# A change to a kernel

A Trainium2 kernel in Tile. Each change is traced through the code before it is run; then its result is given, and at the end why.

## The inputs

From the reference program:

~~~python
kernel_name = 'mk_conv_preact_d4_conv_nhwc96_2ac7f2'
~~~

The reference program's inputs, by name, type and shape:

~~~text
x: float32 [8, 64, 64, 96]
L0_conv_in_proj_w: float32 [384, 96]
L0_conv_conv_w: float32 [192, 1, 3, 3]
L0_conv_conv_b: float32 [192]
L0_conv_x_proj_weight: float32 [4, 38, 192]
L0_conv_dt_projs_weight: float32 [4, 192, 6]
L0_conv_dt_projs_bias: float32 [4, 192]
L0_conv_A_logs: float32 [768, 16]
L0_conv_Ds: float32 [768]
L0_conv_ln_gamma: float32 [192]
L0_conv_ln_beta: float32 [192]
L0_conv_out_proj_w: float32 [96, 192]
L1_conv_in_proj_w: float32 [384, 96]
L1_conv_conv_w: float32 [192, 1, 3, 3]
L1_conv_conv_b: float32 [192]
L1_conv_x_proj_w: float32 [4, 38, 192]
L1_conv_A_logs: float32 [4, 6]
L1_conv_Ds: float32 [4, 6, 32]
L1_conv_dt_bias: float32 [4, 6]
L1_conv_ln_w: float32 [192]
L1_conv_ln_b: float32 [192]
L1_conv_out_proj_w: float32 [96, 192]
L2_conv_in_proj_w: float32 [384, 96]
L2_conv_conv_w: float32 [192, 1, 3, 3]
L2_conv_conv_b: float32 [192]
L2_conv_x_proj_weight: float32 [4, 38, 192]
L2_conv_dt_projs_weight: float32 [4, 192, 6]
L2_conv_dt_projs_bias: float32 [4, 192]
L2_conv_A_logs: float32 [768, 16]
L2_conv_Ds: float32 [768]
L2_conv_out_norm_w: float32 [192]
L2_conv_out_norm_b: float32 [192]
L2_conv_out_proj_w: float32 [96, 192]
L3_conv_W1: float32 [384, 96]
L3_conv_b1: float32 [384]
L3_conv_W2: float32 [96, 384]
L3_conv_b2: float32 [96]
L3_conv_coef: float32 [384, 3]
~~~

## The kernel

This version passes the check below. Parts that the changes do not touch are left out, as marked.

~~~python
from contextlib import ExitStack
import numpy as np
import concourse.bass as bass
import concourse.tile as tile
from concourse import mybir
from concourse._compat import with_exitstack
F32 = mybir.dt.float32
AF = mybir.ActivationFunctionType
ALU = mybir.AluOpType
PSUM = bass.MemoryType.PSUM
DRAM = bass.MemoryType.DRAM
H = W = 64
L = H * W
DM = 96
NST = 16
RK = 6
XR = RK + 2 * NST
K = 4
LC = 512
NCH = L // LC
PARTS = (-2, -1, 0, 1, 3, 4)
NCG = 6
NSG = 4
Q = 128
NQ = L // Q
HID = 384
C_IN = 0
C_XP = C_IN + 384
C_OUT = C_XP + K * 2 * XR
C_CW = C_OUT + 192
C_CB = C_CW + 18
C_D = C_CB + 2
C_G = C_D + 8
# ... lines 34 to 39 stand in the diff
K_TF = K_ID + 128
K_TB = K_TF + 128
K_UF = K_TB + 128
K_UB = K_UF + 128
# ... lines 44 to 50 stand in the diff
    tc: tile.TileContext,
    x: bass.AP,
    w0: bass.AP,
    dt0: bass.AP,
    dx0: bass.AP,
    a0: bass.AP,
    w1: bass.AP,
    r1: bass.AP,
    w2: bass.AP,
    dt2: bass.AP,
    dx2: bass.AP,
# ... lines 62 to 64 left out
    b3: bass.AP,
    consts: bass.AP,
    out: bass.AP,
):
    nc = tc.nc
    batch = x.shape[0]
    wp = ctx.enter_context(tc.tile_pool(name="weights", bufs=1))
    def resident(name, src, shape):
        t = wp.tile(shape, F32, name=name)
        nc.sync.dma_start(t, src)
        return t
    cst = resident("cst", consts, [128, K_ALL])
    w0s = resident("w0s", w0, [DM, C_ALL])
    a0s = resident("a0s", a0, [128, K * 24])
    w1s = resident("w1s", w1, [DM, C_ALL])
    r1s = resident("r1s", r1.partition_broadcast(128), [128, 48])
    w2s = resident("w2s", w2, [DM, C_ALL])
# ... lines 82 to 88 stand in the diff
    tris = (cst[:, K_TF : K_TF + 128], cst[:, K_TB : K_TB + 128])
    past = (cst[:, K_UF : K_UF + 128], cst[:, K_UB : K_UB + 128])
# ... lines 91 to 100 stand in the diff
        nc.scalar.activation(a, a, AF.Exp)
        nc.vector.tensor_scalar_mul(a, a, -1.0)
    def skip_sum(name, w):
        d = wp.tile([DM, 2], F32, name=name)
        nc.vector.tensor_add(d, w[:, C_D : C_D + 2], w[:, C_D + 2 : C_D + 4])
        nc.vector.tensor_add(d, d, w[:, C_D + 4 : C_D + 6])
        nc.vector.tensor_add(d, d, w[:, C_D + 6 : C_D + 8])
        return d
    dsum = (skip_sum("d0", w0s), skip_sum("d1", w1s), skip_sum("d2", w2s))
    w2t = w3bs[:, : 3 * DM].rearrange("p (m c) -> p m c", m=3)
    b1 = w3bs[:, 3 * DM : 3 * DM + 3]
    coef = w3bs[:, 3 * DM + 3 : 3 * DM + 12].rearrange("p (m j) -> p m j", m=3)
    lin = wp.tile([128, 3], F32, name="lin")
    nc.vector.tensor_mul(lin, coef[:, :, 2], b1)
    nc.vector.tensor_add(lin, lin, coef[:, :, 1])
    b2 = wp.tile([128, DM], F32, name="b2")
    with (
        tc.tile_pool(name="setup", bufs=2) as sp,
        tc.tile_pool(name="setup_ps", bufs=1, space=PSUM) as pp,
    ):
        wdts = []
        for i, (dtw, dtx) in enumerate(((dt0, dx0), (dt2, dx2))):
            left = sp.tile([RK, K * 192], F32, name="left")
            nc.sync.dma_start(left, dtx)
            right = sp.tile([RK, K * 192], F32, name="right")
            nc.sync.dma_start(right, dtw)
            wdt = wp.tile([DM, K, 2, 192], F32, name=f"wdt{i}")
            for k in range(K):
                pw = pp.tile([DM, 2, 192], F32, name="pw", bufs=2)
                for hf in range(2):
                    nc.tensor.matmul(
                        pw[:, hf, :],
                        left[:, k * 192 + hf * 96 : k * 192 + hf * 96 + 96],
                        right[:, k * 192 : k * 192 + 192],
                        start=True,
                        stop=True,
# ... lines 137 to 142 stand in the diff
            nc.vector.tensor_scalar_mul(c0, ones, coef[:, m, 0:1])
            nc.tensor.matmul(pb, c0, w2t[:, m, :], start=(m == 0), stop=(m == 2))
        nc.vector.tensor_add(b2, pb, b3s)
    xp = ctx.enter_context(tc.tile_pool(name="residual", bufs=1, space=DRAM))
    def group_norm(sp, pp, xs, tag):
        stats = sp.tile([DM, 8, 6], F32, name="stats")
        for j in range(8):
            nc.vector.bn_stats(stats[:, j, :], xs[:, j * 512 : (j + 1) * 512])
        mv = sp.tile([DM, 2], F32, name="mv")
        nc.vector.bn_aggr(mv, stats)
        pm = pp.tile([DM, 512], F32, name="pm", tag=tag)
        nc.tensor.matmul(pm[:, 0:1], group, mv[:, 0:1], start=True, stop=True)
        sb = sp.tile([DM, 2], F32, name="sb")
        dev = sp.tile([DM, 1], F32, name="dev")
# ... lines 157 to 162 left out
        nc.scalar.activation(dev, pv[:, 0:1], AF.Sqrt, bias=eps[:DM])
        nc.vector.reciprocal(sb[:, 0:1], dev)
        nc.vector.scalar_tensor_tensor(
            sb[:, 1:2], sb[:, 1:2], -1.0, sb[:, 0:1], ALU.mult, ALU.mult
        )
        return sb
    def load(pool, xd):
        xs = pool.tile([DM, L], F32, name="xs", bufs=1)
        for j in range(4):
            s = slice(j * 1024, (j + 1) * 1024)
            nc.sync.dma_start(xs[:, s], xd[:, s])
        return xs
    def front(sp, xd, w, u):
        with (
            tc.tile_pool(name="front", bufs=2) as fp,
            tc.tile_pool(name="front_ps", bufs=4, space=PSUM) as pp,
        ):
            xs = load(fp, xd)
            sb = group_norm(sp, pp, xs, "pf")
# ... lines 182 to 187 left out
            for j in range(8):
                xn = fp.tile([DM, 512], F32, name="xn")
                nc.gpsimd.tensor_scalar(
                    xn, xs[:, j * 512 : (j + 1) * 512], sb[:, 0:1], sb[:, 1:2], ALU.mult, ALU.add
                )
                for hf in range(2):
# ... lines 194 to 197 left out
                    nc.scalar.copy(
# ... lines 199 to 201 left out
            for hf in range(2):
                acc = u[:, hf, :].rearrange("p (r c) -> p r c", c=64)
                for tap in range(9):
                    src = padv[:, hf, tap // 3 : tap // 3 + 64, tap % 3 : tap % 3 + 64]
                    cw = w[:, C_CW + hf * 9 + tap : C_CW + hf * 9 + tap + 1]
                    if tap == 0:
                        nc.vector.tensor_scalar_mul(acc, src, cw)
                    else:
                        nc.vector.scalar_tensor_tensor(acc, src, cw, acc, ALU.mult, ALU.add)
                nc.scalar.activation(
                    u[:, hf, :], u[:, hf, :], AF.Silu, bias=w[:, C_CB + hf : C_CB + hf + 1]
                )
        return sb
    def back(xd, w, sb, y):
        with (
            tc.tile_pool(name="back", bufs=2) as bp,
            tc.tile_pool(name="back_ps", bufs=2, space=PSUM) as pp,
        ):
            xs = load(bp, xd)
            for j in range(8):
                s = slice(j * 512, (j + 1) * 512)
# ... lines 223 to 233 left out
                nc.scalar.activation(rs, pv, AF.Sqrt, bias=eps[:DM])
                nc.vector.reciprocal(rs, rs)
                for hf in range(2):
                    nc.vector.scalar_tensor_tensor(
                        y[:, hf, s], y[:, hf, s], w[:, C_G + hf : C_G + hf + 1], rs, ALU.mult, ALU.mult
                    )
            for j in range(8):
                s = slice(j * 512, (j + 1) * 512)
                xn = bp.tile([DM, 512], F32, name="xn")
                nc.gpsimd.tensor_scalar(
                    xn, xs[:, s], sb[:, 0:1], sb[:, 1:2], ALU.mult, ALU.add
                )
                sz = bp.tile([DM, 2, 512], F32, name="sz")
                for hf in range(2):
# ... lines 248 to 252 left out
                    nc.vector.scalar_tensor_tensor(
# ... lines 254 to 257 left out
                        ALU.add,
                        ALU.mult,
# ... lines 260 to 270 left out
                nc.sync.dma_start(xd[:, s], xs[:, s])
    def view(t, wh, at, n):
        if not wh:
            return t[:, at : at + n]
        return t.rearrange("p (h w) -> p w h", w=64)[:, at // 64 : (at + n) // 64, :]
    def cut(t, wh):
        return t.rearrange("p (w h) -> p w h", h=64) if wh else t
    def selective_scan(w, wdt, a, u, y):
        xproj = w[:, C_XP : C_XP + K * 2 * XR].rearrange("p (k j r) -> p k j r", k=K, j=2)
# ... lines 280 to 287 left out
        with (
            tc.tile_pool(name="dram", bufs=2, space=DRAM) as dp,
            tc.tile_pool(name="chunk", bufs=2) as cp,
            tc.tile_pool(name="soft", bufs=1) as tp,
            tc.tile_pool(name="scan", bufs=3) as gp,
            tc.tile_pool(name="state", bufs=2) as stp,
            tc.tile_pool(name="p_misc", bufs=1, space=PSUM) as pmp,
            tc.tile_pool(name="p_du", bufs=1, space=PSUM) as pup,
            tc.tile_pool(name="p_da", bufs=3, space=PSUM) as pap,
            tc.tile_pool(name="p_y", bufs=1, space=PSUM) as pyp,
            tc.manual_schedule(),
        ):
            made = {}
            def prepare(i):
                k, c = steps[i]
                wh, at = k % 2 == 1, c * LC
                uv = [view(u[:, hf, :], wh, at, LC) for hf in range(2)]
                m = made[i] = {}
                pb = pmp.tile([128, 2, LC], F32, name="pb", tag="misc")
# ... lines 307 to 315 left out
                bcs = tp.tile([32, LC], F32, name="bcs")
                nc.scalar.copy(bcs, pb[:32, 0, :])
                bcd = dp.tile([32, LC], F32, name="bcd")
# ... lines 319 to 330 left out
                m["bc"] = bc = cp.tile([128, 2 * NSG, LC], F32, name="bc")
                src = bcd.rearrange("(j n) l -> n j l", n=4)
# ... lines 333 to 338 left out
                for hf in range(2):
                    bias = w[:, C_DTB + 2 * k + hf : C_DTB + 2 * k + hf + 1]
# ... lines 341 to 343 left out
                def repeat(hf):
                    nc.sync.dma_start(dd[hf * 96 : hf * 96 + 96], delta[:, hf, :])
                    dx = cp.tile([128, 3, LC], F32, name="dx", bufs=3)
                    src = dd[hf * 96 : hf * 96 + 96].rearrange("(q c) l -> c q l", c=32)
                    for n in range(4):
                        nc.sync.dma_start(dx[32 * n : 32 * n + 32], src)
                    m["dx"].append(dx)
                repeat(0)
                yield
                m["du"] = du = tp.tile([DM, 2, LC], F32, name="du")
                for hf in range(2):
                    nc.gpsimd.tensor_mul(
                        cut(du[:, hf, :], wh), cut(delta[:, hf, :], wh), uv[hf]
# ... lines 357 to 359 left out
                m["du2"] = du2 = cp.tile([128, 2, LC], F32, name="du2")
                for n in range(4):
                    nc.sync.dma_start(du2[32 * n : 32 * n + 32], dud)
                yield
                repeat(1)
            def spread(t):
                m, hf = made[t // units], t % units // NSG
                m["pu"] = pu = pup.tile([128, 2, LC], F32, name="pu")
                for q in range(2):
                    rows = slice(32 * q, 32 * q + 32)
                    nc.tensor.matmul(
                        pu[:, q, :], sel[rows, :], m["du"][rows, hf, :], start=True, stop=True
                    )
            def decays(t):
                m, (k, _) = made[t // units], steps[t // units]
                hf, g = t % units // NSG, t % NSG
                m["da", t] = []
                for q in range(3):
                    da = pap.tile([128, LC], F32, name="da")
                    at = 3 * hf + q
                    nc.scalar.activation(
                        da, m["dx"][hf][:, q, :], AF.Exp, scale=av4[:, k, at, g : g + 1]
                    )
                    m["da", t].append(da)
            def with_b(t):
                m, g = made[t // units], t % NSG
                db = gp.tile([128, 2, LC], F32, name="db", bufs=2)
                nc.vector.tensor_mul(
                    db, m["pu"], m["bc"][:, g : g + 1, :].to_broadcast([128, 2, LC])
                )
                m["db", t] = db
            def with_b2(t):
                m, hf, g = made[t // units], t % units // NSG, t % NSG
                db = gp.tile([128, LC], F32, name="db2")
                nc.gpsimd.tensor_mul(db, m["du2"][:, hf, :], m["bc"][:, g, :])
                m["db2", t] = db
            def total_y(t):
                m, hf, g = made[t // units], t % units // NSG, t % NSG
                hc = m.pop(("hc", t))
                if g == 0:
                    sums.append((pyp.tile([DM, LC], F32, name="py"), hf, steps[t // units]))
                for q in range(3):
                    nc.tensor.matmul(
                        sums[-1][0][32 * q : 32 * q + 32, :],
# ... lines 404 to 408 left out
            def add_y():
                py, hf, (k, c) = sums.pop(0)
                yv = view(y[:, hf, :], k % 2 == 1, c * LC, LC)
                nc.vector.tensor_add(yv, yv, cut(py, k % 2 == 1))
            parts = {}
            for i in range(len(steps)):
                for n, at in enumerate(PARTS):
                    parts.setdefault(units * (i - 1) + at, []).append(i)
            going = {}
            def prepare_parts(t):
                for i in parts.get(t, ()):
                    if i not in going:
                        going[i] = prepare(i)
                    next(going[i], None)
# ... lines 423 to 425 left out
            decays(0)
# ... lines 427 to 429 left out
            state = None
            sums = []
            for t in range(total):
# ... lines 433 to 438 left out
                last = 0 if rev else LC - 1
                way = slice(None, None, -1) if rev else slice(None)
                if j == 0:
                    before, state = state, stp.tile([128, 3 * units], F32, name="state")
                if t + 1 < total:
                    decays(t + 1)
# ... lines 445 to 448 left out
                das, db, db2 = m.pop(("da", t)), m.pop(("db", t)), m.pop(("db2", t))
                for q in range(3):
                    at = 3 * j + q
                    init = 0.0 if first else before[:, at : at + 1]
                    nc.vector.tensor_tensor_scan(
# ... lines 454 to 457 left out
                        ALU.mult,
                        ALU.add,
                    )
                nc.scalar.copy(state[:, 3 * j : 3 * j + 3], h[:, :, last])
                if t > NSG and g == 1:
                    add_y()
                hc = gp.tile([128, 3, LC], F32, name="hc", bufs=2)
                nc.gpsimd.tensor_mul(
                    hc, h, m["bc"][:, NSG + g : NSG + g + 1, :].to_broadcast([128, 3, LC])
                )
                if t + 2 < total:
                    with_b2(t + 2)
                if t > 0:
                    total_y(t - 1)
                m["hc", t] = hc
                prepare_parts(t)
            total_y(total - 1)
# ... lines 475 to 650 stand in the diff
            sb = front(lp, xd, w, u)
            y = lp.tile([DM, 2, L], F32, name="y")
            for hf in range(2):
                nc.gpsimd.tensor_scalar_mul(y[:, hf, :], u[:, hf, :], d[:, hf : hf + 1])
            scan(u, y)
            back(xd, w, sb, y)
    def spectral_layer(xd, dst):
        with tc.tile_pool(name="spec", bufs=1) as lp, tc.tile_pool(name="spec2", bufs=2) as sp:
            xs = load(lp, xd)
            xn = lp.tile([DM, L], F32, name="xn")
            xt = lp.tile([64, 64, DM], F32, name="xt", tag="turn")
            x1 = lp.tile([64, 128, DM], F32, name="x1")
            g = lp.tile([128, 128, DM], F32, name="g")
            with tc.tile_pool(name="ps0", bufs=4, space=PSUM) as pp:
                sb = group_norm(lp, pp, xs, "t")
                for j in range(8):
                    s = slice(j * 512, (j + 1) * 512)
                    nc.gpsimd.tensor_scalar(
                        xn[:, s], xs[:, s], sb[:, 0:1], sb[:, 1:2], ALU.mult, ALU.add
                    )
                for h0 in range(0, 64, 4):
                    pt = pp.tile([64, 4, DM], F32, name="pt", tag="t")
                    for i in range(4):
                        nc.tensor.transpose(
                            pt[:, i, :], xn[:, (h0 + i) * 64 : (h0 + i) * 64 + 64], ident[:DM, :DM]
                        )
                    nc.vector.tensor_copy(xt[:, h0 : h0 + 4, :], pt)
                for c0 in range(0, DM, 4):
                    pt = pp.tile([64, 4, 128], F32, name="pt", tag="t")
                    for i in range(4):
                        nc.tensor.matmul(pt[:, i, :], xt[:, :, c0 + i], up, start=True, stop=True)
                    dv = x1[:, :, c0 : c0 + 4].rearrange("p w c -> p c w")
                    if c0 % 8:
                        nc.scalar.copy(dv, pt)
                    else:
                        nc.vector.tensor_copy(dv, pt)
            with (
                tc.tile_pool(name="ps1", bufs=2, space=PSUM) as pp,
                tc.tile_pool(name="ps3", bufs=3, space=PSUM) as ph,
            ):
                for w0_ in range(0, 128, 4):
# ... lines 692 to 694 left out
                    x2 = sp.tile([DM, 4 * 128], F32, name="x2")
                    nc.scalar.copy(x2, p2.rearrange("p a b -> p (a b)"))
                    f = sp.tile([128, 3, 4 * 128], F32, name="f")
                    for m in range(3):
# ... lines 699 to 702 left out
                        nc.scalar.activation(
# ... lines 704 to 706 left out
                            scale=coef[:, m, 2:3],
                            bias=lin[:, m : m + 1],
                        )
                        nc.vector.scalar_tensor_tensor(
                            f[:, m, :], p3, b1[:, m : m + 1], f[:, m, :], ALU.add, ALU.mult
# ... lines 712 to 722 left out
                    nc.vector.tensor_add(
                        g[:, w0_ : w0_ + 4, :], p4, b2.unsqueeze(1).to_broadcast([128, 4, DM])
                    )
            with tc.tile_pool(name="ps2", bufs=3, space=PSUM) as pp:
                g2 = lp.tile([128, 64, DM], F32, name="g2", tag="turn")
                for c0 in range(0, DM, 8):
# ... lines 729 to 732 left out
                    if c0 % 16:
                        nc.scalar.copy(dv, p5)
                    else:
                        nc.vector.tensor_copy(dv, p5)
                for h0 in range(0, 64, 4):
# ... lines 738 to 740 left out
                    for i in range(4):
                        nc.tensor.transpose(
                            p7[:, i, :], xs[:, (h0 + i) * 64 : (h0 + i) * 64 + 64], ident[:DM, :DM]
                        )
                    res = sp.tile([64, 4, DM], F32, name="res")
                    nc.scalar.copy(res, p7)
                    nc.vector.tensor_add(res, res, p6)
                    nc.sync.dma_start(dst[:, h0 : h0 + 4, :], res)
    for b in range(batch):
        xd = xp.tile([DM, L], F32, name="xd")
        with (
            tc.tile_pool(name="load", bufs=1) as lp,
            tc.tile_pool(name="load_ps", bufs=2, space=PSUM) as pp,
        ):
            src = x[b : b + 1].rearrange("b h w c -> (b h w) c")
            src = src.rearrange("(t p) c -> p t c", p=128)
            tok = lp.tile([128, 32, DM], F32, name="tok")
            for j in range(4):
                eng = nc.sync if j % 2 == 0 else nc.scalar
                eng.dma_start(tok[:, j * 8 : j * 8 + 8, :], src[:, j * 8 : j * 8 + 8, :])
            for j in range(8):
                pt = pp.tile([DM, 4, 128], F32, name="pt")
                for i in range(4):
                    nc.tensor.transpose(pt[:, i, :], tok[:, 4 * j + i, :], ident)
                xs = lp.tile([DM, 512], F32, name="xs", bufs=2)
                nc.vector.tensor_copy(xs, pt.rearrange("p a b -> p (a b)"))
                nc.sync.dma_start(xd[:, j * 512 : (j + 1) * 512], xs)
        mamba_layer(xd, w0s, dsum[0], lambda u, y: selective_scan(w0s, wdts[0], a0s, u, y))
        mamba_layer(xd, w1s, dsum[1], lambda u, y: chunked_scan(w1s, u, y))
        mamba_layer(xd, w2s, dsum[2], lambda u, y: selective_scan(w2s, wdts[1], a2s, u, y))
        dst = out[b : b + 1].rearrange("b h w c -> (b h) w c").rearrange("h w c -> w h c")
        spectral_layer(xd, dst)
def _constants():
    c = np.zeros((128, K_ALL), np.float64)
    m = np.arange(128)
    r, s = m[:, None], m[None, :]
    c[:DM, K_SEL : K_SEL + 128] = r[:DM] % 32 == s % 32
    c[:, K_RED : K_RED + 32] = r % 32 == s[:, :32]
    c[:, K_ID : K_ID + 128] = r == s
    c[:, K_TF : K_TF + 128] = r <= s
# ... lines 781 to 786 stand in the diff
    keep_dn = np.where(f < 32, 1.0, np.where(f == 32, 0.5, 0.0))
    wave = np.cos(2 * np.pi * (m[:, None, None] * (m[None, :, None] - m[None, None, :]) % 128) / 128)
    low_up = np.einsum("k,kij->ij", keep_up, wave) / 128
    low_dn = np.einsum("k,kij->ij", keep_dn, wave) / 128
    c[:64, K_UP : K_UP + 128] = 2 * low_up[:, ::2].T
    c[:, K_DN : K_DN + 64] = low_dn[::2, :].T
    return c.astype(np.float32)
def _halves(v):
    v = np.asarray(v)
    lead = v.shape[:-1]
    v = v.reshape(*lead, 2, DM)
    return np.moveaxis(v, -1, 0).reshape(DM, -1)
def _pack(in_proj, conv_w, conv_b, x_proj, ds, gamma, beta, out_proj, dt_bias=None):
    xproj = np.asarray(x_proj).reshape(K, XR, 2, DM).transpose(3, 0, 2, 1).reshape(DM, -1)
    conv = np.asarray(conv_w).reshape(2, DM, 9).transpose(1, 0, 2).reshape(DM, -1)
    parts = [
        np.asarray(in_proj).T,
        xproj,
        np.asarray(out_proj).reshape(DM, 2, DM).transpose(2, 1, 0).reshape(DM, -1),
        conv,
        _halves(conv_b),
        _halves(np.asarray(ds).reshape(K, 192)),
        _halves(gamma),
        _halves(beta),
        np.zeros((DM, 8), np.float32) if dt_bias is None else _halves(dt_bias),
    ]
    return np.ascontiguousarray(np.concatenate(parts, axis=1))
def _arrays(inputs):
    i = {k: np.asarray(v) for k, v in inputs.items()}
    def selective(p, gamma, beta):
# ... lines 817 to 827 left out
        dtw = np.ascontiguousarray(i[p + "dt_projs_weight"].transpose(2, 0, 1).reshape(RK, K * 192))
        dtx = np.ascontiguousarray(
            i[p + "x_proj_weight"][:, :RK].transpose(1, 0, 2).reshape(RK, K * 192)
        )
        a = i[p + "A_logs"].reshape(K, NCG, 32, NSG, 4).transpose(4, 2, 0, 1, 3)
        return w, dtw, dtx, np.ascontiguousarray(a.reshape(128, K * 24))
# ... lines 834 to 846 left out
    r1 = np.concatenate([i[p + "dt_bias"].reshape(-1), i[p + "A_logs"].reshape(-1)])
    p = "L3_conv_"
    w3b = np.concatenate(
# ... lines 850 to 856 left out
    return {
# ... lines 858 to 868 left out
        "w3a": np.ascontiguousarray(i[p + "W1"].T),
        "w3b": np.ascontiguousarray(w3b),
        "b3": i[p + "b2"],
        "consts": _constants(),
    }
def kernel(**inputs):
# ... lines 875 to 878 left out
    for name, a in _arrays(inputs).items():
        a = np.ascontiguousarray(a)
        arrays[f"in_{name}_dram"] = a
        args.append(
            nc.dram_tensor(
# ... lines 884 to 886 left out
    shape = np.asarray(inputs["x"]).shape
    args.append(nc.dram_tensor("out_0_dram", shape, F32, kind="ExternalOutput").ap())
# ... lines 889 to 892 left out
~~~

## The check

Each version is built for the chip and then run in the instruction-level simulator with its race detector on. The run must end, and the outputs must be finite and agree with the reference within bounds. A version can fail by a data race, a semaphore race, a deadlock, NaN or inf, wrong values, a read of memory that it has not written, or a refusal by the build. The simulator fills memory that was never written with NaN and refuses most reads of bytes that still belong to an earlier tile. Tile gives a tile its slot at its first write; tiles of one tag take their slots in the order in which the code first writes them, while other ready work may be reordered; a deadlock over slots is found when the kernel is built. The race detector takes semaphore waits and drains, with what follows from them, as order. Queue order serves between TensorE's matmuls and transposes, except in the row-tile case below; on another engine it does not order a compute instruction's write after an earlier compute instruction's read, whatever the distance. It also counts as data races, when nothing orders them, two engines on one PSUM bank and 32-partition quadrant, reads included; two matmuls from different row tiles of one tiling mode into one bank and quadrant; and two Pool instructions in which different Q7 cores both read or both write the same 16 partitions, the cores being counted from each operand's start partition. A wait on an engine's compute instruction covers its earlier compute instructions. Most reads of SBUF or PSUM bytes last written under another tensor's name are refused, padding included.

## Change 1, to the kernel above

~~~diff
--- before.py
+++ after.py
@@ -34,6 +34,7 @@
 C_B = C_G + 2
 C_DTB = C_B + 2
 C_ALL = C_DTB + 8
+LWC = 6 * RK + 2
 K_SEL = 0
 K_RED = K_SEL + 128
 K_ID = K_RED + 32
@@ -44,7 +45,11 @@
 K_GRP = K_UB + 128
 K_UP = K_GRP + 96
 K_DN = K_UP + 128
-K_ALL = K_DN + 64
+K_LW = K_DN + 64
+K_DIA = K_LW + 2 * LWC
+K_S6 = K_DIA + 6
+K_BLK = K_S6 + 4 * 96
+K_ALL = K_BLK + 192
 @with_exitstack
 def tile_vision_stack(
     ctx: ExitStack,
@@ -82,7 +87,6 @@
     a2s = resident("a2s", a2, [128, K * 24])
     w3as = resident("w3as", w3a, [DM, HID])
     w3bs = resident("w3bs", w3b, [128, 3 * DM + 12])
-    b3s = resident("b3s", b3.partition_broadcast(128), [128, DM])
     sel = cst[:DM, K_SEL:K_RED]
     red = cst[:, K_RED:K_ID]
     ident = cst[:, K_ID : K_ID + 128]
@@ -91,10 +95,12 @@
     group = cst[:DM, K_GRP : K_GRP + 96]
     up = cst[:64, K_UP : K_UP + 128]
     down = cst[:, K_DN : K_DN + 64]
+    lw_fixed = cst[:, K_LW : K_LW + 2 * LWC].rearrange("p (i r) -> p i r", i=2)
+    heads = cst[:, K_DIA : K_DIA + RK]
+    sel6 = cst[:, K_S6 : K_S6 + 4 * 96].rearrange("p (j m) -> p j m", j=4)
+    block = cst[:DM, K_BLK : K_BLK + 192]
     eps = wp.tile([128, 1], F32, name="eps")
     nc.vector.memset(eps, 1e-5)
-    ones = wp.tile([128, 128], F32, name="ones")
-    nc.vector.memset(ones, 1.0)
     avg = wp.tile([DM, DM], F32, name="avg")
     nc.vector.memset(avg, 1.0 / 192)
     for a in (a0s, a2s, r1s[:, 24:48]):
@@ -137,6 +143,10 @@
                     )
                 nc.vector.tensor_copy(wdt[:, k, :, :], pw)
             wdts.append(wdt)
+        ones = sp.tile([128, 128], F32, name="ones", bufs=1)
+        nc.vector.memset(ones, 1.0)
+        b3s = sp.tile([128, DM], F32, name="b3s", bufs=1)
+        nc.sync.dma_start(b3s, b3.partition_broadcast(128))
         pb = pp.tile([128, DM], F32, name="pb")
         for m in range(3):
             c0 = sp.tile([128, 128], F32, name="c0")
@@ -475,176 +485,299 @@
             add_y()
     def chunked_scan(w, u, y):
         xproj = w[:, C_XP : C_XP + K * 2 * XR].rearrange("p (k j r) -> p k j r", k=K, j=2)
-        for o in range(2):
-            with (
-                tc.tile_pool(name="order", bufs=1) as op,
-                tc.tile_pool(name="chunk1", bufs=2) as cp,
-                tc.tile_pool(name="state1", bufs=3) as stp,
-            ):
-                xt = op.tile([128, NQ, 192], F32, name="xt")
-                xd = op.tile([128, NQ, 2, XR], F32, name="xd")
-                dt = op.tile([128, NQ, 2, RK], F32, name="dt")
-                dt_a = op.tile([128, NQ, 2, RK], F32, name="dt_a")
-                e_cum = op.tile([128, NQ, 2, RK], F32, name="e_cum")
-                d_end = op.tile([128, NQ, 2, RK], F32, name="d_end")
-                e_all = op.tile([128, NQ, 2, RK], F32, name="e_all")
-                t1 = op.tile([128, NQ, 2, RK], F32, name="t1")
-                with (
-                    tc.tile_pool(name="pt", bufs=2, space=PSUM) as ptp,
-                    tc.tile_pool(name="px", bufs=2, space=PSUM) as pxp,
-                    tc.tile_pool(name="pc", bufs=1, space=PSUM) as pcp,
-                ):
-                    for c in range(NQ):
-                        if o == 0:
-                            uv = [u[:, hf, c * Q : (c + 1) * Q] for hf in range(2)]
-                        else:
-                            uc = cp.tile([DM, 2, Q], F32, name="uc")
-                            for hf in range(2):
-                                nc.gpsimd.tensor_copy(
-                                    cut(uc[:, hf, :], True), view(u[:, hf, :], True, c * Q, Q)
-                                )
-                            uv = [uc[:, hf, :] for hf in range(2)]
-                        pt = ptp.tile([128, 192], F32, name="pt")
-                        for hf in range(2):
-                            nc.tensor.transpose(
-                                pt[:, hf * 96 : hf * 96 + 96], uv[hf], ident[:DM, :DM]
-                            )
-                        nc.scalar.copy(xt[:, c, :], pt)
-                        if c % 4 == 0:
-                            px = pxp.tile([128, 4, 2, XR], F32, name="px")
-                        for hf in range(2):
+        yr = y.rearrange("p j (h w) -> p j w h", w=64)
+        with tc.tile_pool(name="both", bufs=1) as bo, tc.tile_pool(name="bcd", bufs=1, space=DRAM) as bdp:
+            lw = bo.tile([128, 2, NQ, LWC], F32, name="lw")
+            for i in range(2):
+                (nc.gpsimd.tensor_copy if i else nc.vector.tensor_copy)(
+                    lw[:, i, :, :], lw_fixed[:, i : i + 1, :].to_broadcast([128, NQ, LWC])
+                )
+            bts = [bo.tile([DM, 4 * Q], F32, name=f"bt{n}") for n in range(2)]
+            for bt in bts:
+                nc.gpsimd.memset(bt, 0.0)
+            bcds = [bdp.tile([32, L], F32, name=f"bcd{k}") for k in range(K)]
+            for o in range(2):
+                with tc.tile_pool(name="order", bufs=1) as op:
+                    chunked_order(o, xproj, u, y, yr, lw, bts, bcds, op)
+    def chunked_order(o, xproj, u, y, yr, lw, bts, bcds, op):
+        xt = op.tile([128, NQ, 192], F32, name="xt")
+        xd = op.tile([128, NQ, 2, RK + NST], F32, name="xd")
+        dt = op.tile([128, NQ, 2, RK], F32, name="dt")
+        d_end = op.tile([128, NQ, 2, RK], F32, name="d_end")
+        with (
+            tc.tile_pool(name="turn", bufs=2) as cp,
+            tc.tile_pool(name="pt", bufs=2, space=PSUM) as ptp,
+            tc.tile_pool(name="px", bufs=2, space=PSUM) as pxp,
+            tc.tile_pool(name="pc", bufs=2, space=PSUM) as pcp,
+            tc.tile_pool(name="pr", bufs=2, space=PSUM) as prp,
+        ):
+            for j in range(2):
+                for i in range(2):
+                    k = o + 2 * i
+                    pr = prp.tile([128, 4 * Q], F32, name="pr")
+                    for hf in range(2):
+                        for g in range(4):
                             nc.tensor.matmul(
-                                px[:, c % 4, :, :],
-                                uv[hf],
-                                xproj[:, o::2, hf, :],
+                                pr[32 * g : 32 * g + 32, :],
+                                xproj[:, k, hf, RK:XR],
+                                view(u[:, hf, :], o == 1, (4 * j + g) * 4 * Q, 4 * Q),
                                 start=(hf == 0),
                                 stop=(hf == 1),
                             )
-                        if c % 4 == 3:
-                            nc.vector.tensor_copy(xd[:, c - 3 : c + 1, :, :], px)
-                    for i in range(2):
-                        k = o + 2 * i
-                        bias = r1s[:, k * RK : (k + 1) * RK]
-                        nc.vector.tensor_add(
-                            t1[:, :, i, :],
-                            xd[:, :, i, 0:RK],
-                            bias.unsqueeze(1).to_broadcast([128, NQ, RK]),
+                    bcs = cp.tile([128, 4 * Q], F32, name="bcs")
+                    nc.vector.tensor_copy(bcs, pr)
+                    for g in range(4):
+                        at = (4 * j + g) * 4 * Q
+                        nc.sync.dma_start(
+                            bcds[k][:, at : at + 4 * Q], bcs[32 * g : 32 * g + 32, :]
                         )
-                    nc.scalar.activation(dt, t1, AF.Softplus)
-                    for i in range(2):
-                        k = o + 2 * i
-                        a = r1s[:, 24 + k * RK : 24 + (k + 1) * RK]
-                        nc.vector.tensor_mul(
-                            dt_a[:, :, i, :],
-                            dt[:, :, i, :],
-                            a.unsqueeze(1).to_broadcast([128, NQ, RK]),
+            for c in range(NQ):
+                if o == 0:
+                    uv = [u[:, hf, c * Q : (c + 1) * Q] for hf in range(2)]
+                else:
+                    uc = cp.tile([DM, 2, Q], F32, name="uc", bufs=4)
+                    nc.gpsimd.tensor_copy(cut(uc[:, 0, :], True), view(u[:, 0, :], True, c * Q, Q))
+                    nc.scalar.copy(cut(uc[:, 1, :], True), view(u[:, 1, :], True, c * Q, Q))
+                    uv = [uc[:, hf, :] for hf in range(2)]
+                pt = ptp.tile([128, 192], F32, name="pt")
+                for hf in range(2):
+                    nc.tensor.transpose(pt[:, hf * 96 : hf * 96 + 96], uv[hf], ident[:DM, :DM])
+                (nc.vector.tensor_copy if c % 2 else nc.scalar.copy)(xt[:, c, :], pt)
+                if c % 4 == 0:
+                    px = pxp.tile([128, 4, 2, RK + NST], F32, name="px")
+                for hf in range(2):
+                    nc.tensor.matmul(
+                        px[:, c % 4, :, :],
+                        uv[hf],
+                        xproj[:, o::2, hf, : RK + NST],
+                        start=(hf == 0),
+                        stop=(hf == 1),
+                    )
+                if c % 4 == 3:
+                    nc.vector.tensor_copy(xd[:, c - 3 : c + 1, :, :], px)
+            for i in range(2):
+                k = o + 2 * i
+                bias = r1s[:, k * RK : (k + 1) * RK]
+                nc.vector.tensor_add(
+                    dt[:, :, i, :],
+                    xd[:, :, i, 0:RK],
+                    bias.unsqueeze(1).to_broadcast([128, NQ, RK]),
+                )
+            nc.scalar.activation(dt, dt, AF.Softplus)
+            for i in range(2):
+                k = o + 2 * i
+                a = r1s[:, 24 + k * RK : 24 + (k + 1) * RK]
+                dt_a = lw[:, i, :, RK : 2 * RK]
+                nc.vector.tensor_mul(
+                    dt_a, dt[:, :, i, :], a.unsqueeze(1).to_broadcast([128, NQ, RK])
+                )
+                pe = pcp.tile([128, NQ, RK], F32, name="pe")
+                nc.tensor.matmul(pe, past[i], dt_a, start=True, stop=True)
+                nc.scalar.activation(d_end[:, :, i, :], pe, AF.Exp)
+            nc.vector.tensor_mul(d_end, d_end, dt)
+        with (
+            tc.tile_pool(name="quad", bufs=3) as qp,
+            tc.tile_pool(name="chunk1", bufs=4) as cp,
+            tc.tile_pool(name="state1", bufs=3) as stp,
+            tc.tile_pool(name="p_quad", bufs=2, space=PSUM) as pqp,
+            tc.tile_pool(name="p_seg", bufs=2, space=PSUM) as psg,
+            tc.tile_pool(name="p_y", bufs=1, space=PSUM) as pyp,
+            tc.tile_pool(name="p_st", bufs=1, space=PSUM) as pst,
+            tc.manual_schedule(),
+        ):
+            quads = {}
+            count = [0]
+            def quad(i, base):
+                m = quads[i, base] = {}
+                here = slice(base * Q, (base + 4) * Q)
+                src = bcds[o + 2 * i]
+                bt = bts[count[0] % 2]
+                count[0] += 1
+                nc.sync.dma_start(bt[:NST], src[:NST, here])
+                cr = qp.tile([DM, 4 * Q], F32, name="cr", bufs=2)
+                for h in range(RK):
+                    nc.sync.dma_start(cr[NST * h : NST * h + NST], src[NST:, here])
+                pl = pqp.tile([128, 2, 256], F32, name="pl", tag="quad")
+                for part, at in ((0, RK), (1, 0)):
+                    for j in range(4):
+                        nc.tensor.matmul(
+                            pl[32 * j : 32 * j + 32, part, :Q],
+                            lw[:, i, base + j, at : at + 32],
+                            tris[i],
+                            start=True,
+                            stop=True,
                         )
-                        pc = pcp.tile([128, NQ, RK], F32, name="pc", bufs=2)
-                        nc.tensor.matmul(pc, tris[i], dt_a[:, :, i, :], start=True, stop=True)
-                        nc.scalar.activation(e_cum[:, :, i, :], pc, AF.Exp)
-                        pe = pcp.tile([128, NQ, RK], F32, name="pe", bufs=2)
-                        nc.tensor.matmul(pe, past[i], dt_a[:, :, i, :], start=True, stop=True)
-                        nc.scalar.activation(d_end[:, :, i, :], pe, AF.Exp)
-                    nc.vector.tensor_mul(d_end, d_end, dt)
-                    pa = pcp.tile([128, NQ, 2, RK], F32, name="pa", tag="pc", bufs=2)
-                    nc.tensor.matmul(pa, ones, dt_a, start=True, stop=True)
-                    nc.scalar.activation(e_all, pa, AF.Exp)
-                with (
-                    tc.tile_pool(name="p_bc", bufs=1, space=PSUM) as pbp,
-                    tc.tile_pool(name="p_cb", bufs=1, space=PSUM) as pcb,
-                    tc.tile_pool(name="p_seg", bufs=2, space=PSUM) as psg,
-                    tc.tile_pool(name="p_yc", bufs=1, space=PSUM) as pyc,
-                    tc.tile_pool(name="p_st", bufs=1, space=PSUM) as pst,
-                ):
-                    for i in range(2):
-                        k = o + 2 * i
-                        state = None
-                        order = range(NQ) if i == 0 else range(NQ - 1, -1, -1)
-                        for n, c in enumerate(order):
-                            if n % 4 == 0:
-                                base = c - c % 4
-                                uv = [
-                                    view(u[:, hf, :], o == 1, base * Q, 4 * Q) for hf in range(2)
-                                ]
-                                bc = cp.tile([NST, 2, 4 * Q], F32, name="bc")
-                                for m in range(2):
-                                    pb = pbp.tile([NST, 4 * Q], F32, name="pb")
-                                    at = RK + NST * m
-                                    for hf in range(2):
-                                        nc.tensor.matmul(
-                                            pb,
-                                            xproj[:, k, hf, at : at + NST],
-                                            uv[hf],
-                                            start=(hf == 0),
-                                            stop=(hf == 1),
-                                        )
-                                    nc.scalar.copy(bc[:, m, :], pb)
-                            here = slice((c % 4) * Q, (c % 4) * Q + Q)
-                            cb = pcb.tile([128, Q], F32, name="cb")
+                yield
+                m["lr"] = lr = qp.tile([128, 2, Q], F32, name="lr", bufs=4)
+                nc.scalar.copy(lr, pl[:, :, :Q])
+                m["rr"] = rr = qp.tile([128, RK, Q], F32, name="rr")
+                nc.gpsimd.tensor_mul(
+                    rr,
+                    lr[:, 1:2, :].to_broadcast([128, RK, Q]),
+                    heads.unsqueeze(2).to_broadcast([128, RK, Q]),
+                )
+                yield
+                pd = pqp.tile([128, 4, Q], F32, name="pd", tag="quad")
+                for j in range(4):
+                    nc.tensor.matmul(
+                        pd[:DM, j, :], sel6[:, j, :], lr[:, 0, :], start=True, stop=True
+                    )
+                cb = pqp.tile([128, 4, Q], F32, name="cb", tag="quad")
+                for j in range(4):
+                    at = slice(j * Q, j * Q + Q)
+                    nc.tensor.matmul(cb[:, j, :], bt[:, at], cr[:, at], start=True, stop=True)
+                yield
+                m["ec"] = ec = qp.tile([DM, 4, Q], F32, name="ec")
+                nc.scalar.activation(ec, pd[:DM], AF.Exp)
+                m["cbm"] = cbm = qp.tile([128, 4, Q], F32, name="cbm", bufs=4)
+                nc.vector.tensor_mul(cbm, cb, tris[i].unsqueeze(1).to_broadcast([128, 4, Q]))
+                yield
+                m["ce"] = ce = qp.tile([DM, 4, Q], F32, name="ce", bufs=4)
+                nc.gpsimd.tensor_mul(ce, ec, cr.rearrange("p (j t) -> p j t", j=4))
+            items = []
+            for n in range(NQ):
+                items += [(0, n), (1, NQ - 1 - n)]
+            states = [None, None]
+            live = {}
+            def by_head(v, n):
+                return v.unsqueeze(2).to_broadcast([128, RK, n])
+            def sums(n):
+                for e in (n, n + 1):
+                    i, c = items[e]
+                    live[e] = it = {"sg": psg.tile([128, 2, 4, Q], F32, name="sg")}
+                    if e + 2 < len(items):
+                        it["bw"] = bw = cp.tile([128, RK, NST], F32, name="bw")
+                        nc.gpsimd.tensor_mul(
+                            bw,
+                            xd[:, c, i, RK : RK + NST]
+                            .unsqueeze(1)
+                            .to_broadcast([128, RK, NST]),
+                            by_head(d_end[:, c, i, :], NST),
+                        )
+                for p in range(2):
+                    for e in (n, n + 1):
+                        i, c = items[e]
+                        m, j = quads[i, c - c % 4], c % 4
+                        rows = slice(32 * j, 32 * j + 32)
+                        nc.tensor.matmul(
+                            live[e]["sg"][:, p, :3, :],
+                            m["lr"][rows, 0, :],
+                            m["rr"][rows, 3 * p : 3 * p + 3, :],
+                            start=True,
+                            stop=True,
+                        )
+            def decays(n):
+                for e in (n, n + 1):
+                    i, c = items[e]
+                    it = live[e]
+                    it["wt"] = wt = cp.tile([128, RK, Q], F32, name="wt")
+                    sg = it.pop("sg")[:, :, :3, :]
+                    nc.scalar.activation(sg, sg, AF.Abs)
+                    nc.scalar.activation(
+                        wt.rearrange("p (a h) t -> p a h t", a=2), sg, AF.Exp, scale=-1.0
+                    )
+                    it["xdt"] = xdt = cp.tile([128, RK, 32], F32, name="xdt")
+                    nc.gpsimd.tensor_mul(
+                        xdt,
+                        xt[:, c, :].rearrange("p (h d) -> p h d", h=RK),
+                        by_head(dt[:, c, i, :], 32),
+                    )
+            def shares(n):
+                if "bw" not in live[n]:
+                    return
+                st = pst.tile([DM, 2, 192], F32, name="st")
+                for e in (n, n + 1):
+                    i, c = items[e]
+                    it = live[e]
+                    it["st"] = st[:, i, :]
+                    nc.tensor.matmul(
+                        st[:, i, :],
+                        it["bw"].rearrange("p h n -> p (h n)"),
+                        xt[:, c, :],
+                        start=True,
+                        stop=True,
+                    )
+            def weights(n):
+                for e in (n, n + 1):
+                    i, c = items[e]
+                    m, j, it = quads[i, c - c % 4], c % 4, live[e]
+                    it["before"] = states[i]
+                    if "st" in it:
+                        new = stp.tile([DM, 192], F32, name=f"state{i}")
+                        if states[i] is None:
+                            nc.vector.tensor_mul(new, it["st"], block)
+                        else:
+                            own = stp.tile([DM, 192], F32, name="own", bufs=1)
+                            nc.vector.tensor_mul(own, it["st"], block)
+                            last = Q - 1 if i == 0 else 0
+                            nc.vector.scalar_tensor_tensor(
+                                new,
+                                states[i],
+                                m["ec"][:, j, last : last + 1],
+                                own,
+                                ALU.mult,
+                                ALU.add,
+                            )
+                        states[i] = new
+                    nc.vector.tensor_mul(
+                        it["wt"],
+                        it["wt"],
+                        m["cbm"][:, j : j + 1, :].to_broadcast([128, RK, Q]),
+                    )
+            def outputs(n):
+                py = pyp.tile([DM, 2, 2, Q], F32, name="py")
+                for e in (n, n + 1):
+                    i, c = items[e]
+                    m, j, it = quads[i, c - c % 4], c % 4, live[e]
+                    it["py"] = py[:, i, :, :]
+                    for hf in range(2):
+                        for q in range(3):
+                            h = 3 * hf + q
                             nc.tensor.matmul(
-                                cb, bc[:, 0, here], bc[:, 1, here], start=True, stop=True
+                                py[32 * q : 32 * q + 32, i, hf, :],
+                                it["xdt"][:, h, :],
+                                it["wt"][:, h, :],
+                                start=True,
+                                stop=it["before"] is None,
                             )
-                            cbm = cp.tile([128, Q], F32, name="cbm")
-                            nc.vector.tensor_mul(cbm, cb, tris[i])
-                            r = cp.tile([128, RK, Q], F32, name="r")
-                            nc.gpsimd.tensor_mul(
-                                r,
-                                tris[i].unsqueeze(1).to_broadcast([128, RK, Q]),
-                                dt_a[:, c, i, :].unsqueeze(2).to_broadcast([128, RK, Q]),
+                        if it["before"] is not None:
+                            nc.tensor.matmul(
+                                py[:, i, hf, :],
+                                it["before"][:, 96 * hf : 96 * hf + 96],
+                                m["ce"][:, j, :],
+                                start=False,
+                                stop=True,
                             )
-                            wt = cp.tile([128, RK, Q], F32, name="wt")
-                            for p in range(2):
-                                hs = slice(3 * p, 3 * p + 3)
-                                sg = psg.tile([128, 3, Q], F32, name="sg")
-                                nc.tensor.matmul(sg, past[i], r[:, hs, :], start=True, stop=True)
-                                nc.scalar.activation(wt[:, hs, :], sg, AF.Exp)
-                            nc.vector.tensor_mul(
-                                wt, wt, cbm.unsqueeze(1).to_broadcast([128, RK, Q])
-                            )
-                            xc = xt[:, c, :].rearrange("p (h d) -> p h d", h=RK)
-                            def by_head(v, rows=128):
-                                return v.unsqueeze(2).to_broadcast([rows, RK, 32])
-                            xdt = cp.tile([128, RK, 32], F32, name="xdt")
-                            nc.gpsimd.tensor_mul(xdt, xc, by_head(dt[:, c, i, :]))
-                            yp = pyc.tile([128, RK, 32], F32, name="yp")
-                            for hd in range(RK):
-                                nc.tensor.matmul(
-                                    yp[:, hd, :], wt[:, hd, :], xdt[:, hd, :], start=True, stop=True
-                                )
-                            yc = cp.tile([128, RK, 32], F32, name="yc")
-                            if state is None:
-                                nc.vector.tensor_copy(yc, yp)
-                            else:
-                                yi = pyc.tile([128, RK, 32], F32, name="yi")
-                                nc.tensor.matmul(
-                                    yi, bc[:, 1, here], state, start=True, stop=True
-                                )
-                                nc.vector.tensor_mul(yc, yi, by_head(e_cum[:, c, i, :]))
-                                nc.vector.tensor_add(yc, yc, yp)
-                            if n + 1 < NQ:
-                                xde = cp.tile([128, RK, 32], F32, name="xde")
-                                nc.gpsimd.tensor_mul(xde, xc, by_head(d_end[:, c, i, :]))
-                                sp = pst.tile([NST, RK, 32], F32, name="sp")
-                                nc.tensor.matmul(
-                                    sp, xd[:, c, i, RK : RK + NST], xde, start=True, stop=True
-                                )
-                                before, state = state, stp.tile([NST, RK, 32], F32, name="state")
-                                if before is None:
-                                    nc.vector.tensor_copy(state, sp)
-                                else:
-                                    nc.vector.tensor_mul(
-                                        state, before, by_head(e_all[:NST, c, i, :], NST)
-                                    )
-                                    nc.vector.tensor_add(state, state, sp)
-                            yt = pyc.tile([DM, 2, Q], F32, name="yt")
-                            ycf = yc.rearrange("p h d -> p (h d)")
-                            for hf in range(2):
-                                nc.tensor.transpose(
-                                    yt[:, hf, :], ycf[:, hf * 96 : hf * 96 + 96], ident
-                                )
-                            for hf in range(2):
-                                yv = view(y[:, hf, :], o == 1, c * Q, Q)
-                                nc.vector.tensor_add(yv, yv, cut(yt[:, hf, :], o == 1))
+            def add_y(n):
+                for e in (n, n + 1):
+                    i, c = items[e]
+                    py = live.pop(e)["py"]
+                    if o == 0:
+                        yv = y[:, :, c * Q : c * Q + Q]
+                    else:
+                        yv = yr[:, :, 2 * c : 2 * c + 2, :]
+                        py = py.rearrange("p j (w h) -> p j w h", h=64)
+                    nc.vector.tensor_add(yv, yv, py)
+            parts = {}
+            for p in range(NQ // 4):
+                for i, base in ((0, 4 * p), (1, NQ - 4 - 4 * p)):
+                    for n in range(5):
+                        parts.setdefault(4 * p - 6 + i + n, []).append((n % 2 == 0, (i, base)))
+            going = {}
+            for n in range(-6, NQ):
+                def at(f, t):
+                    if 0 <= t < NQ:
+                        f(2 * t)
+                at(decays, n + 1)
+                at(outputs, n)
+                at(shares, n + 1)
+                for _, key in sorted(parts.get(n, ()), key=lambda x: x[0]):
+                    if key not in going:
+                        going[key] = quad(*key)
+                    next(going[key], None)
+                at(weights, n + 1)
+                at(add_y, n)
+                at(sums, n + 2)
     def mamba_layer(xd, w, d, scan):
         with tc.tile_pool(name="layer", bufs=1) as lp:
             u = lp.tile([DM, 2, L], F32, name="u")
@@ -781,6 +914,14 @@
     c[:, K_TB : K_TB + 128] = r >= s
     c[:, K_UF : K_UF + 128] = r > s
     c[:, K_UB : K_UB + 128] = r < s
+    for i, edge in enumerate((0, 127)):
+        c[edge, K_LW + i * LWC : K_LW + i * LWC + RK] = -1
+        c[edge, K_LW + i * LWC + 2 * RK : K_LW + i * LWC + 3 * RK] = 1
+    h = np.arange(RK)
+    c[:, K_DIA : K_DIA + RK] = (m[:, None] % 32 < 2 * RK) & (m[:, None] % 32 % RK == h)
+    for j in range(4):
+        c[:, K_S6 + 96 * j : K_S6 + 96 * j + 96] = r == 32 * j + s[:, :96] // NST
+    c[:DM, K_BLK : K_BLK + 192] = r[:DM] // NST == np.arange(192)[None, :] // 32
     c[:DM, K_GRP : K_GRP + 96] = (r[:DM] // 3 == s[:, :DM] // 3) / 3.0
     f = np.minimum(m, 128 - m)
     keep_up = np.where(f <= 32, 1.0, 0.0)
~~~

### Trace

1. Hunks in order.
- Constants: LWC = 6*6+2 = 38. K_LW, K_DIA, K_S6 and K_BLK are appended, and K_ALL becomes 1746.
- `b3s` and `ones` leave the resident pool for "setup", bufs=1.
- New views are `lw_fixed`, `heads`, `sel6` and `block`.
- `chunked_scan` is rewritten. Pool "both" holds `lw` and two `bt` tiles, and DRAM holds four `bcd` tiles. `chunked_order` has a preparation phase (PSUM tags pt, px, pe, pr) and a manually scheduled phase (tags quad, sg, py, st; SBUF tags cr, lr, rr, ec, cbm, ce, bw, wt, xdt, state0/1, own).
- `_constants` fills the new columns.

2. Setup move. `ones` is memset and `b3s` is loaded before `c0` and `nc.vector.tensor_add(b2, pb, b3s)`. The old chunked code's only other use of `ones` is removed. Both names are written before they are read.

3. PSUM space. Preparation uses 2+2+2+2 = 8 banks. In the second phase, quad tiles of at most 2 KiB take 2 banks. `sg` [2,4,128] fp32 is 4 KiB, so two buffers take 4 banks. `py` is 512 fp32, 1 bank, and `st` is 384 fp32, 1 bank. The total is exactly 8.

4. SBUF space in the second phase.
- Residents: cst 6984, three w tiles 11040, a0s and a2s 768, r1s 192, w3as 1536, w3bs 1200, avg and b2 768, wdt 12288, plus small tiles, about 34900 in all.
- u and y: 65536. both: 9728+4096 = 13824. order: 24576+5632+1536+1536 = 33280.
- quad: cr 4096, lr 4096, rr 9216, ec 6144, cbm 8192, ce 8192 = 39936. chunk1: 1536+12288+3072 = 16896. state1: 4608+768 = 5376.
- The sum is about 209750 against about 208 KiB, as the Trainium skill's SBUF page gives. It fits with roughly 3 KB to spare.

5. Does the new decay algebra hold? `lw` columns are [-1 ×6, dt_a ×6, 1 ×6, 0 ×20]. The -1 and 1 sit at the edge row only, where `tris[i]` is all ones (row 0 for r<=s, row 127 for r>=s). With at=6, `lr[:,0]` rows are cum(6), 1(6), 0(20). With at=0, `lr[:,1]` rows are -1(6), cum(6), then rows that `heads` zeroes. So `sg` is cum_t - cum_s for each head. It is non-positive on the unmasked side, and exp(-|x|) equals exp(x) there. The other side stays at most 1 and `cbm` is zero on it. The values match the old `past`/`r` product.

6. State path. `sel6` picks row 32j+h for rows 16h..16h+15, so `ec` = exp(cum_t). `bw` times `xt` gives [96,192], and `block` keeps h == h'. `last` is 127 forwards and 0 backwards, the chunk total in both. `ce` = ec·C feeds `before`. `bt` rows 16–95 are memset to zero and `cr` is written on all 96 rows, so `cb` has no unwritten operand.

7. Accumulation bits. In `outputs`, three `start=True` matmuls fill quadrants 0–2 at columns (i, hf), then one `start=False` matmul covers those 96 rows before the next start. A later start clears only bits of finished groups. In `pr`, the four groups open together are in different quadrants, and the PSUM page makes the zero region bank × quadrant. Both are sound.

8. Row tiles. `sums` uses K=32 at 32j, and for items (0,t) and (1,31-t) the j differ. Each item has its own `sg` tile, and p=0 and p=1 are in separate banks. A slot returns only after the `decays` reads. No two row tiles meet in one bank.

9. Quad timing. The generator for (i, p) runs step s at n = 4p-6+i+s. Call i=0 A(p) and i=1 B(p). Step 0 writes cr and pl; 1 writes lr and rr; 2 writes pd and cb; 3 writes ec and cbm; 4 writes ce. For the PSUM tag at n=-3, A0's step 3 (odd, sorted first) frees pd and cb before B0's step 2 takes them. At n=-2, B0's step 3 precedes A1's step 0. Two slots suffice. For `cr`, A0's step 4 at n=-2 was appended before A1's step 0, so two suffice there too.

10. Is `rr` given enough slots? It inherits bufs=3, while `lr`, with the same last reader, has bufs=4. A(p) writes rr at 4p-5 and B(p) at 4p-4. The last reader is `m["rr"][rows, 3 * p : 3 * p + 3, :]` in `sums` for t=4p+3. That call is made by `at(sums, n + 2)` at n=4p+1. First writes run A0 (-5), B0 (-4), A1 (-1), B1 (0). At n=0 the tiles A0 and B0 still await sums for t=3 at n=1, and A1 is not yet used. B1 is a fourth live tile over three slots, so its `nc.gpsimd.tensor_mul(rr, ...)` waits for TensorE's sums(t=3).

11. Can TensorE reach sums(t=3) meanwhile? Pool's sequence at n=0 is xdt(t=1), rr(B1), then at the end `bw` for t=2 inside sums(t=2). TensorE at n=1 issues outputs(t=1), whose inputs are ready, then shares(t=2), which reads `it["bw"]` for t=2, and only then sums(t=3). In written order this closes: rr(B1) waits for sums(3), sums(3) stands behind shares(2), shares(2) waits for bw(2), and bw(2) stands behind rr(B1). The block is under `tc.manual_schedule()`, so lifting bw(2) past rr(B1) is not to be expected.

12. Does `ec` with bufs=3 do the same? B1's step 3 is at n=2, and A0's last read is weights(t=3), also at n=2 but later in the text. The reader is VectorE. Its inputs for t=3 come from decays(3) and shares(3) at n=2, issued before the quad steps, and cbm(B1) needs only `cb`. ScalarE waits forward here without a cycle. `lr`, `cbm` and `ce` have four slots; for lr, A2 comes at n=3, after the last use at n=1.

13. Remaining places. `bt` alternates, and its next writer comes four trips later. The two `bcds` that an order loads are fully written in its preparation before any of its quad loads. `new` and `own` take one PSUM operand each. No Pool operand is in PSUM.

14. Weighing. Arithmetic, banks and space hold. The one fault is the fourth live `rr` tile at n=0, met in the first order and certain if the manual order is kept on each engine. It would be found as a slot deadlock at build. The doubt is whether the builder may still move bw(2) ahead. The forecast is a deadlock.

Verdict before the run: it deadlocks (chance of passing: 30 in 100).

### Result

The version deadlocked.

~~~text
DeadlockException: Deadlock detected!
Tile rr_8186 (needed by I-8187, InstTensorTensor from kernel.py::614) is waiting for a slot of tag 'rr' (without tag= or offset=, a tile's tag is its name) of pool 'quad' (bufs=3); all of that tag's slots are held by rr_8026, rr_8047, rr_8121.
Tile cr_8323 (needed by I-8324, InstDMACopy from kernel.py::599) is waiting for a slot of tag 'cr' (without tag= or offset=, a tile's tag is its name) of pool 'quad' (bufs=2); all of that tag's slots are held by cr_8080, cr_8126.
If the tiles on a line above must be live at the same time, raise bufs= for their tag or give some of them another tag.
  line 1030, in kernel: with tile.TileContext(nc) as tc:
~~~

## Trying a fix

Steps 10 and 11 found it: rr_8186 is B1's tile, and rr_8026, rr_8047 and rr_8121 are A0, B0 and A1. The cr_8323 line follows, since A1's `ce` stands behind `rr` on Pool. The repair needs a fourth `rr` slot, with space returned from `ce`.

~~~diff
--- before.py
+++ after.py
@@ -611,5 +611,5 @@
                 m["lr"] = lr = qp.tile([128, 2, Q], F32, name="lr", bufs=4)
                 nc.scalar.copy(lr, pl[:, :, :Q])
-                m["rr"] = rr = qp.tile([128, RK, Q], F32, name="rr")
+                m["rr"] = rr = qp.tile([128, RK, Q], F32, name="rr", bufs=4)
                 nc.gpsimd.tensor_mul(
                     rr,
@@ -633,5 +633,5 @@
                 nc.vector.tensor_mul(cbm, cb, tris[i].unsqueeze(1).to_broadcast([128, 4, Q]))
                 yield
-                m["ce"] = ce = qp.tile([DM, 4, Q], F32, name="ce", bufs=4)
+                m["ce"] = ce = qp.tile([DM, 4, Q], F32, name="ce", bufs=3)
                 nc.gpsimd.tensor_mul(ce, ec, cr.rearrange("p (j t) -> p j t", j=4))
             items = []
~~~

B1's `rr` takes a free slot; A2's comes at n=3, after sums(3). With padding and the norm tiles, step 4's total is near 210150, so 3072 more bytes would pass about 212,800. Three `ce` slots return 2048: B1's `ce` at n=3 follows outputs(3), A0's last reader. The net is near 211200. The `ec` wait at n=2 shows no cycle. Left-out tiles and values now reached for the first time remain the risk. Chance of passing: 80 in 100.

The patched version passed the check.

The run confirms that the build no longer deadlocks and that three `ce` slots serve. It does not show that the `ce` cut was necessary: the two hunks ran only together, and the space estimate counts padding and tiles beyond step 4. The patched version was not run on a chip. The patch cures the fault for the check and gives up one spare `ce` slot. "needs a fourth `rr` slot" is too strong: issuing the `bw` product before the quad steps would also open the cycle.

## Why change 1 failed

The deciding rule is the message's: a tile waits until a slot of its tag is free. The order comes from the code: under `tc.manual_schedule()` each engine keeps the written order, so a slot wait on a reader written later is safe only if that reader needs nothing queued behind the waiting write.

Before the change, the chunked scan had no `tc.manual_schedule()`, and each `r` was written and read within one chunk's text, so its slot never waited for a reader written later.

On a chip. The build stops while the instructions are being ordered, so no program exists and nothing reaches a chip.

The trace in hindsight. The forecast was right, and by the true cause. Steps 10 and 11 decided it, and their trips and last read hold when recounted.

Step 13 is false in "`new` and `own` take one PSUM operand each": only the first `new` of a direction reads `it["st"]`. Later ones read `states[i]`, `ec` and `own`, none in PSUM.

Step 11 rested on an expectation that the manual order is kept ("is not to be expected"); the result fits it. The `cr` line of the message does not refute step 9, whose order holds when Pool advances. The listed terms of step 4 recount to about 209750 bytes, without padding. In the patched version the fourth `rr` slot adds 3072 bytes and the dropped `ce` slot returns 2048.

To carry over. When a manually scheduled pipeline prefetches tiles, count per tag the tiles written from each tile's own first write up to its last read, that tile included. Where the count exceeds `bufs`, follow that reader's engine queue back, and the queues of the engines that it waits for, to see whether any of it needs work queued behind the waiting write.
